# A change to a kernel

A Trainium2 kernel in Tile. Each change is traced through the code before it is run; then its result is given, and at the end why.

## The inputs

From the reference program:

~~~python
kernel_name = 'mk_conv_seq_d4_conv_nchw512_0ebaa5'
~~~

The reference program's inputs, by name, type and shape:

~~~text
x: float32 [8, 512, 32, 32]
L0_conv_gn_scale: float32 [512]
L0_conv_gn_bias: float32 [512]
L0_conv_qkv_w: float32 [1536, 512]
L0_conv_qkv_b: float32 [1536]
L0_conv_proj_w: float32 [512, 512]
L0_conv_proj_b: float32 [512]
L0_conv_inl_w: float32 [512, 512]
L0_conv_inl_b: float32 [512]
L1_conv_Wq: float32 [64, 512]
L1_conv_bq: float32 [64]
L1_conv_Wk: float32 [64, 512]
L1_conv_bk: float32 [64]
L1_conv_Wv: float32 [512, 512]
L1_conv_bv: float32 [512]
L2_conv_bias: float32 [512]
L2_conv_up_filter: float32 [12]
L2_conv_down_filter: float32 [12]
L3_conv_router_w: float32 [8, 512]
L3_conv_router_b: float32 [8]
L3_conv_w1: float32 [8, 128, 512, 1, 1]
L3_conv_w2: float32 [8, 128, 128, 3, 3]
L3_conv_w3: float32 [8, 512, 128, 1, 1]
L3_conv_g1: float32 [128]
L3_conv_b1: float32 [128]
L3_conv_m1: float32 [128]
L3_conv_v1: float32 [128]
L3_conv_g2: float32 [128]
L3_conv_b2: float32 [128]
L3_conv_m2: float32 [128]
L3_conv_v2: float32 [128]
L3_conv_g3: float32 [512]
L3_conv_b3: float32 [512]
L3_conv_m3: float32 [512]
L3_conv_v3: float32 [512]
~~~

## The kernel

This version passes the check below. Parts that the changes do not touch are left out, as marked.

~~~python
from contextlib import ExitStack, nullcontext
import concourse.bass as bass
import concourse.tile as tile
from concourse import mybir
from concourse.bass import ts
from concourse.masks import make_identity
from concourse._compat import with_exitstack
F32 = mybir.dt.float32
BF16 = mybir.dt.bfloat16
AF = mybir.ActivationFunctionType
ALU = mybir.AluOpType
AX = mybir.AxisListType
PSUM = bass.MemoryType.PSUM
DRAM = bass.MemoryType.DRAM
P = 128
B, C, H, W = 8, 512, 32, 32
S = H * W
CC = C // P
SC = S // P
HALF = 512
NH = 8
HD = C // NH
NE = 8
# ... lines 24 to 26 left out
QR = C // 2
WX = 2 * C + 9 * P
WU = 2 * C + 12 * P
NR = P // NE
NL = W // NE
WE = NE * WX
# ... lines 33 to 41 left out
def tile_sequence(ctx: ExitStack, tc: tile.TileContext, a: dict, out: bass.AP, shifted: bool):
    nc = tc.nc
    run = "s" if shifted else "u"
    const = ctx.enter_context(tc.tile_pool(name=f"const_{run}", bufs=1))
    big = ctx.enter_context(tc.tile_pool(name=f"big_{run}", bufs=7))
    work = ctx.enter_context(tc.tile_pool(name=f"work_{run}", bufs=2))
    small = ctx.enter_context(tc.tile_pool(name=f"small_{run}", bufs=4))
    spill = ctx.enter_context(tc.tile_pool(name=f"spill_{run}", bufs=1, space=DRAM))
    ps_sc = ctx.enter_context(tc.tile_pool(name=f"ps_sc_{run}", bufs=2, space=PSUM))
    ps_tp = ctx.enter_context(tc.tile_pool(name=f"ps_tp_{run}", bufs=2, space=PSUM))
    ps_mm = ctx.enter_context(tc.tile_pool(name=f"ps_mm_{run}", bufs=2, space=PSUM))
    def big_tile(name, shape):
        return big.tile(shape, F32, tag="big", name=name)
    def bank(pool=None, name="mm"):
        pool = pool or ps_mm
        return pool.tile([P, HALF], F32, tag="bank", name=name)
    def tmp(name, n=HALF):
        if n == HALF:
            return work.tile([P, n], F32, tag="half", name=name, bufs=4)
        return work.tile([P, n], F32, tag="tmp", name=name, bufs=6)
    def sums(name):
        return work.tile([P, S], F32, tag="sums", name=name, bufs=2)
# ... lines 64 to 100 left out
    def layer2_constants():
        both = big_tile("setup", [P, 2, S])
        setup, apart = both[:, 0, :], both[:, 1, :]
# ... lines 104 to 119 left out
        at_up_h = count("up_h", [[-2, W]], 5, 1)
# ... lines 121 to 128 left out
        def placed(name, idx, taps):
            n = idx.shape[1]
            t = scratch(f"placed_{name}", n)
            at = apart[:, 0 : n * NTAP].rearrange("p (n k) -> p n k", k=NTAP)
# ... lines 133 to 136 left out
            nc.vector.tensor_tensor(at, at, wide[1], ALU.mult)
            nc.vector.tensor_reduce(t, at, AX.X, ALU.add)
            return t
        def turned(name, op, t):
            rows, n = op.shape[1], t.shape[1]
# ... lines 142 to 146 left out
            ps = bank(ps_tp, f"turned_{name}")
            nc.tensor.transpose(ps[:, 0:rows], wide[0:rows, :], ident[0:rows, 0:rows])
            nc.vector.tensor_copy(op, ps[:, 0:rows])
        yield
        t = placed("up_h", at_up_h, taps_up)
        yield
        turned("up_h", up_h, t)
        yield
        t = placed("up_v", at_up_v, taps_up)
        yield
        turned("up_v", up_v, t)
        yield
        t = placed("dn_h", at_dn_h, taps_dn)
        yield
        turned("dn_h", dn_h, t)
        yield
        nc.vector.tensor_scalar_mul(dn_v, placed("dn_v", at_dn_v, taps_dn), SQRT2)
        yield
    across = [
        spill.tile([UP * H, QR], F32, name=f"across_{run}_{e}", tag=f"across_{e}") for e in range(2)
    ]
    back = [
        spill.tile([UP * H, QR], F32, name=f"back_{run}_{e}", tag=f"back_{e}") for e in range(2)
# ... lines 170 to 174 left out
    pooled = const.tile([P, CC, B], F32, name="pooled")
    router_w = const.tile([P, CC, NE], F32, name="router_w")
    router_b = const.tile([P, NE], F32, name="router_b")
    rw = const.tile([P, B, NE], F32, name="rw")
    blend = {
        "early": const.tile([P, B, NL], F32, name="blend_early"),
        "last": const.tile([P, 2, NR], F32, name="blend_last"),
    }
    nc.gpsimd.memset(blend["last"], 0.0)
    nc.gpsimd.memset(blend["early"], 0.0)
    here = {"last": ident.rearrange("p (g e) -> p g e", e=NE)}
    folded = const.tile([P, NL, NE], F32, name="folded")
    nc.vector.tensor_reduce(
        folded.rearrange("p l e -> p (l e)"), ident.rearrange("p (r k) -> p k r", k=W),
        AX.X, ALU.add,
    )
    here["early"] = folded
    mixed = {
        "early": spill.tile([P, WE], F32, name=f"mixed_{run}", tag="mixed"),
        "last": spill.tile([NR, WE], F32, name=f"mixed_last_{run}", tag="mixed_last"),
    }
    def mixed_of(b):
        if b == EARLY:
            return [(slice(0, P), mixed["last"].rearrange("g (p c) -> (g p) c", c=WX))]
        rows = [mixed["early"][W * r + NL * b : W * r + NL * b + NL, :] for r in range(4)]
        return [
            (slice(W * r, W * r + W), row.rearrange("g (p c) -> (g p) c", c=WX))
            for r, row in enumerate(rows)
        ]
    class Router:
        def __init__(self, first, n):
            self.images, self.n = slice(first, first + n), n
            self.name = f"{first}_{n}"
        def sums(self):
            n = self.n
            t = tmp(f"parts_{self.name}")[:, 0 : n * CC * NE]
            parts = t.rearrange("p (b c e) -> p b c e", b=n, c=CC)
            means = pooled[:, :, self.images].rearrange("p c b -> p b c")
            for c in range(CC):
                nc.vector.tensor_tensor(
                    parts[:, :, c, :], means[:, :, c].unsqueeze(2).to_broadcast([P, n, NE]),
                    router_w[:, c, :].unsqueeze(1).to_broadcast([P, n, NE]), ALU.mult,
                )
            nc.vector.tensor_add(parts[:, :, 0:2, :], parts[:, :, 0:2, :], parts[:, :, 2:4, :])
            self.parts = parts[:, :, 0, :]
            nc.vector.tensor_add(self.parts, self.parts, parts[:, :, 1, :])
        def logits(self):
            n, rw_b = self.n, rw[:, self.images, :]
            ps = ps_sc.tile([P, S], F32, tag="scores", name=f"router_{self.name}")
            nc.tensor.matmul(ps[:, 0 : n * NE], ones, self.parts, start=True, stop=True)
            for b in range(n):
                nc.vector.scalar_tensor_tensor(
                    rw_b[:, b, :], ps[:, ts(b, NE)], 1.0 / S, router_b, ALU.mult, ALU.add
# ... lines 228 to 233 left out
        def operator(self, which):
            for _ in self.operators(which):
                pass
        def operators(self, which):
            mask, to = here[which], blend[which]
            n = mask.shape[1]
            for b in range(self.n):
                t = tmp(f"here_{self.name}_{b}")[:, 0 : n * NE]
                t = t.rearrange("p (g e) -> p g e", e=NE)
                gate = rw[:, self.images, :][:, b, :].unsqueeze(1).to_broadcast([P, n, NE])
                nc.vector.tensor_tensor(t, mask, gate, ALU.mult)
                nc.vector.tensor_reduce(to[:, b, :], t, AX.X, ALU.add)
                yield
    PIECES = WE // HALF
    PER = -(-PIECES // 4)
    def counts(t):
        return [max(0, min(2, PER - 2 * t, PIECES - PER * c - 2 * t)) for c in range(4)]
    def load_experts(name, t):
        tile = big_tile(f"{name}_{t}", [P, 4, 2 * HALF])
        for c, n in enumerate(counts(t)):
            if n > 0:
                at = (PER * c + 2 * t) * HALF
                nc.sync.dma_start(tile[:, c, 0 : n * HALF], a["experts"][:, at : at + n * HALF])
        return tile
    def blend_early():
        op = blend["early"].rearrange("p b l -> p (b l)")
# ... lines 260 to 296 stand in the diff
        def load(t):
            tiles[t] = load_experts("last_experts", t)
        n_tiles = -(-PER // 2)
        load(0)
        yield
        for t in range(n_tiles):
            if t + 1 < n_tiles:
                load(t + 1)
            counted = counts(t)
            dst = tmp(f"mix_last_{t}", S)
            for i in range(2):
                if not counted[0] > i:
                    continue
                ps = bank(ps_tp, f"mix_last_{t}_{i}")
                last = 0
                for c in range(4):
                    if counted[c] > i:
                        nc.tensor.matmul(
                            ps[W * c : W * c + W, :], op, tiles[t][:, c, ts(i, HALF)],
                            start=True, stop=True,
                        )
                        last = W * c + W
                nc.scalar.copy(dst[0:last, ts(i, HALF)], ps[0:last, :])
                if i == counted[0] - 1:
                    for c in range(4):
                        n = counted[c] * HALF
                        at = (PER * c + 2 * t) * HALF
                        if n:
                            nc.sync.dma_start(
                                mixed["last"][:, at : at + n], dst[W * c : W * c + NR, 0:n]
                            )
                yield
    spilled = [spill.tile([C, S], F32, name=f"spill_{run}_{b}", tag=f"spill_{b}") for b in range(B)]
    def row_shifts(name, q, k, dst):
        neg_max = small.tile([P, SC], F32, tag="neg_max", name=f"neg_max_{name}")
        for ic in range(SC):
            ps = ps_sc.tile([P, S], F32, tag="scores", name=f"rows_{name}_{ic}")
# ... lines 334 to 338 left out
        ps = ps_sc.tile([P, S], F32, tag="scores", name=f"shift_{name}")
# ... lines 340 to 343 left out
    def scores_T(ps, k, q, shift):
        for r in range(2):
            nc.tensor.matmul(ps[r], k[r], q[r], start=True, stop=(shift is None))
        if shift is not None:
# ... lines 348 to 351 left out
    def channel_stats(b, x):
        stats = small.tile([P, CC, 2, 6], F32, tag="stats", bufs=1, name=f"stats_{b}")
        mv = small.tile([P, CC, 2], F32, tag="mv", bufs=2, name=f"mv_{b}")
        for cc in range(CC):
# ... lines 356 to 358 left out
            yield mv
# ... lines 360 to 369 left out
    def norm_factors(b, mv, made):
        mean_c, var_c = mv[:, :, 0], mv[:, :, 1]
        ps = ps_sc.tile([P, S], F32, tag="scores", name=f"gn_mean_{b}")
# ... lines 373 to 379 left out
        yield
        ps = ps_sc.tile([P, S], F32, tag="scores", name=f"gn_var_{b}")
        nc.tensor.matmul(ps[:, 0:CC], group_mean, dev, start=True, stop=True)
        mul = small.tile([P, CC], F32, tag="gmul", bufs=2, name=f"gmul_{b}")
        nc.scalar.activation(mul, ps[:, 0:CC], AF.Sqrt, bias=eps)
        nc.vector.reciprocal(mul, mul)
        nc.vector.tensor_mul(mul, mul, gn_scale)
        add = small.tile([P, CC], F32, tag="gadd", bufs=2, name=f"gadd_{b}")
        nc.vector.tensor_mul(add, mean, mul)
        nc.vector.tensor_sub(add, gn_bias, add)
        made.extend((mul, add))
        yield
    def group_norm(x, mul, add, eng):
        for cc in range(CC):
            at, by = x[:, cc, :], (mul[:, cc : cc + 1], add[:, cc : cc + 1])
            if eng is nc.vector:
                eng.tensor_scalar(at, at, *by, ALU.mult, ALU.add)
# ... lines 397 to 404 left out
    stored = {
        key: spill.tile([P, len(PARTS), 2, QR], F32, name=f"stored_{run}_{key}", tag=f"w_{key}")
        for key in ("q", "k", "v", "inl", "proj", "v1")
    }
    def weight(key, b):
        if not b:
            return weight_sums(key, *weight_quarters(key, tmp(f"raw_{key}", S)))
        t = wpool.tile([P, len(PARTS), 2, QR], F32, tag="w", name=f"w_{key}_{b}", bufs=3)
        nc.sync.dma_start(t, stored[key])
        return t
    def weight_quarters(key, raw):
        t = wpool.tile([P, len(PARTS), 2, QR], F32, tag="w", name=f"w_{key}_0", bufs=3)
        src = a["qkv_wT"][:, "qkv".index(key) * C :] if key in "qkv" else a[key + "_wT"]
        raw = raw.rearrange("p (a cc o) -> p a cc o", a=2, o=QR)
        a21, a22 = raw[:, 0], raw[:, 1]
        for dst, i, j in ((t[:, 0], 0, 0), (t[:, 1], 0, 1), (a21, 1, 0), (a22, 1, 1)):
            nc.sync.dma_start(
                dst, src[j * QR : j * QR + QR, i * QR : i * QR + QR].rearrange(
# ... lines 423 to 426 left out
    def weight_sums(key, t, a21, a22, held=None):
        if held is not None:
            for i in (3, 5, 2):
                nc.gpsimd.tensor_copy(t[:, i, 0, 0:1], held)
# ... lines 431 to 434 left out
        nc.gpsimd.tensor_scalar(t[:, 2], a22, -1.0, None, ALU.mult)
        nc.gpsimd.dma_start(stored[key], t)
        return t
    def first_sums(t, a21, a22, held):
        nc.vector.tensor_copy(t[:, 3, 0, 0:1], held)
# ... lines 440 to 450 left out
        at = ((0, 1), (7, 2), (6, 3), (5, 4))
# ... lines 452 to 455 left out
        operands = ((b12, b11), (b22, t[0][cc]), (b22, b12), (t[1][cc], b21))
# ... lines 457 to 463 left out
    def product(name, wt, src, sums_of, made, rows=False, within=None):
        banks = {"A": [bank(name=f"{name}_A{u}") for u in range(2)]}
        for key in "XY":
            two = ps_sc.tile([P, S], F32, tag="scores", name=f"{name}_{key}")
            banks[key] = [two[:, ts(u, HALF)] for u in range(2)]
        b11, b21, b22 = src[:, 0:2, 0:HALF], src[:, 2:4, 0:HALF], src[:, 2:4, HALF:S]
        order = (
            ("P1", "A", "A11", b11), ("C11", "A", "A12", b21), ("U2", "X", "S2", 1),
            ("U3", "X", "S3", 2), ("C22", "Y", "S1", 0), ("C21", "X", "-A22", 3),
            ("C12", "Y", "S4", b22),
        )
        for what, key, part, data in order:
            part = wt[:, PARTS.index(part)]
            if isinstance(data, int):
                data = sums_of[data]
            else:
                data = [data[:, cc] for cc in range(2)]
            opens = what in ("P1", "U2", "C22")
            steps = [(u, s, cc) for u in range(2) for s in range(2 if rows else 1) for cc in range(2)]
            if within is not None and what == "U2":
                steps.sort(key=lambda step: step[2])
            for u, s, cc in steps:
                ps = banks[key][u]
                if rows:
                    at = (2 * u + s) * P
                    dst, lhs, rhs = ps[:, ts(s, QR)], data[cc][:, at : at + P], part[:, cc]
                else:
                    dst, lhs, rhs = ps, part[:, cc, ts(u, P)], data[cc]
                nc.tensor.matmul(
                    dst, lhs, rhs, start=(opens and s == 0 and cc == 0),
                    stop=(cc == 1 and s == rows), skip_group_check=True,
                )
                if within is not None and what == "P1" and (u, cc) == (0, 1):
                    within()
            for u in range(2):
                made(what, u, banks[key][u])
            yield
    def all_of(gen):
        for _ in gen:
            pass
# ... lines 504 to 511 left out
    def in_turn(name, wt, src, sums_of, made, rows=False, two_pools=False):
        opened = 0
        terms = {
            "P1": ("A11", src[:, 0:2, 0:HALF]), "C11": ("A12", src[:, 2:4, 0:HALF]),
            "U2": ("S2", 1), "U3": ("S3", 2), "C22": ("S1", 0), "C21": ("-A22", 3),
            "C12": ("S4", src[:, 2:4, HALF:S]),
        }
        alternate = ("P1", "U2", "C11", "U3", "C22", "C21", "C12")
        opens = {"P1": "A", "U2": "X", "C22": "Y"}
        runs = {"P1": "A", "C11": "A", "U2": "X", "U3": "X", "C21": "X", "C22": "Y", "C12": "Y"}
        for u in range(2):
            banks = {}
            for what in alternate:
                part, data = terms[what]
                part = wt[:, PARTS.index(part)]
                if isinstance(data, int):
                    data = sums_of[data]
                else:
                    data = [data[:, cc] for cc in range(2)]
                if what in opens:
                    pool = (ps_mm, ps_tp)[opened % 2] if two_pools else ps_mm
                    opened += 1
                    banks[opens[what]] = bank(pool, f"{name}_{opens[what]}{u}")
                ps = banks[runs[what]]
                for s in range(2 if rows else 1):
                    for cc in range(2):
                        if rows:
                            at = (2 * u + s) * P
                            dst, lhs, rhs = ps[:, ts(s, QR)], data[cc][:, at : at + P], part[:, cc]
                        else:
                            dst, lhs, rhs = ps, part[:, cc, ts(u, P)], data[cc]
                        nc.tensor.matmul(
                            dst, lhs, rhs, start=(what in opens and s == 0 and cc == 0),
                            stop=(cc == 1 and s == rows), skip_group_check=True,
                        )
                made(what, u, ps)
                yield
    def channels(name, dst, bias, apart=False):
        keep = {}
        def made(what, u, ps):
            lo, hi = bias[:, u : u + 1], bias[:, u + 2 : u + 3]
            first, second = slice(0, HALF), slice(HALF, S)
# ... lines 554 to 561 left out
            else:
                at, add, term = {
# ... lines 564 to 569 left out
    def positions(name, dst, row=None, apart=False):
        keep = {}
        def made(what, u, ps):
# ... lines 573 to 584 left out
            second = first if row is None else two(keep["P1+"][u])
# ... lines 586 to 598 left out
            else:
                to, term = {
# ... lines 601 to 634 left out
    def residual(name, x):
        keep = {}
        def made(what, u, ps):
            x11, x12 = x[:, u, 0:HALF], x[:, u, HALF:S]
            x21, x22 = x[:, u + 2, 0:HALF], x[:, u + 2, HALF:S]
            lo, hi = proj_b[:, u : u + 1], proj_b[:, u + 2 : u + 3]
            if what == "P1":
                if u == 0:
                    keep["P1"] = pair_tmp(f"{name}_P1")
                nc.scalar.copy(keep["P1"][u], ps)
                return
            dst, add = {
                "C11": (x11, lo), "U2": (x12, lo), "U3": (x22, hi), "C21": (x21, hi),
                "C22": (x22, None), "C12": (x12, None),
            }[what]
            if add is None:
                nc.vector.tensor_add(dst, ps, dst)
            else:
                nc.vector.scalar_tensor_tensor(dst, ps, add, dst, ALU.add, ALU.add)
            t = keep["P1"][u]
            if what == "U2":
                nc.vector.tensor_add(x12, x12, t)
            elif what == "U3":
                lower = x[:, u + 2, :].rearrange("p (h n) -> p h n", h=2)
                nc.vector.tensor_add(
                    lower, lower, t.unsqueeze(1).to_broadcast([P, 2, HALF])
                )
        return made
# ... lines 663 to 676 left out
    def early_exp(b):
        early = small.tile([P, 1], F32, tag="early", bufs=1, name=f"early_{b}")
        tc.keep_in_program_order(nc.scalar.activation(early, eps, AF.Exp))
    def first_qkv(h, w):
# ... lines 681 to 690 left out
        q, parts = queries(0, h, t, w)
# ... lines 692 to 694 left out
        k, parts = keys(0, h, t, w)
        for _ in range(2):
# ... lines 697 to 700 left out
        v, parts = values(0, h, t, w)
# ... lines 702 to 712 left out
    def layer0(b, q, k, v, w):
        hf = big_tile(f"hf_{b}", [P, CC, S])
        rows = [slice(HD * r, HD * r + HD) for r in range(2)]
# ... lines 716 to 727 left out
        def scores(t):
            g, jc = divmod(t, SC)
            oc, sh = groups[g]
            apart = t == 1
# ... lines 732 to 734 left out
                pair = ps_sc.tile([P, S], F32, tag="scores", name=f"scores_{b}_{t}")
# ... lines 736 to 768 left out
            elif jc == SC - 1:
                nc.vector.scalar_tensor_tensor(
                    accs[g], accs[g], 1.0, e, ALU.mult, ALU.add,
                    accum_out=seen_sums[:, b, g : g + 1],
                )
        def weighted(t):
            g, jc = divmod(t, SC)
            oc, sh = groups[g]
            e = exps.pop(t)
            if jc == 0:
                pool = (ps_mm, ps_tp)[g % 2]
                avs[g] = [bank(pool, f"av_{b}_{g}_{r}") for r in range(2)]
            for r in range(2):
                for c in range(2):
                    nc.tensor.matmul(
                        avs[g][r][rows[c]], v[rows[r], jc, ts(2 * oc + c, HD)],
                        e[rows[r], ts(c, HALF)],
                        start=(jc == 0), stop=(jc == SC - 1),
                    )
            if jc == SC - 1:
                part = tmp(f"part_{b}_{g}", HALF)
                nc.scalar.copy(part, avs[g][0])
                nc.vector.tensor_add(hf[:, oc, ts(sh, HALF)], avs[g][1], part)
        def totalled(g):
            acc, ps = accs.pop(g), avs.pop(g)[0]
            for r in range(2):
                nc.tensor.matmul(
                    ps[rows[r]], ones[:, 0:HD], acc[:, ts(r, HALF)], start=True, stop=True
                )
            totals[g] = ps
            copies[g] = tmp(f"inv_{b}_{g}", HALF)
        def inverse(g, part):
            at = ts(part, QR)
            nc.vector.reciprocal(copies[g][:, at], totals[g][:, at])
        def scaled(g):
            oc, sh = groups[g]
            dst = hf[:, oc, ts(sh, HALF)]
# ... lines 806 to 821 left out
        def totalled_pair(g):
            ps = avs.pop(g)[0]
            del avs[g - 1]
            for r in range(2):
                for j, which in enumerate((g - 1, g)):
                    part = slice(HD * j + W * r, HD * j + W * r + W)
                    nc.tensor.matmul(
                        ps[part], ones[:, 0:W], accs[which][:, ts(r, HALF)], start=True, stop=True
# ... lines 830 to 832 left out
            copies[g] = tmp(f"inv_{b}_{g}", HALF)
        def widened(g):
            for j, which in enumerate((g - 1, g)):
                t = wide_inv[which] = tmp(f"wide_inv_{b}_{which}", HALF)
                for r in range(2):
                    src = copies[g][HD * j + W * r : HD * j + W * r + W, :]
                    for at in (HD * r, HD * r + W):
                        nc.sync.dma_start(t[at : at + W, :], src)
        def scaled_by(g):
            oc, sh = groups[g]
            dst = hf[:, oc, ts(sh, HALF)]
# ... lines 844 to 858 left out
        with tc.manual_schedule(engines={engines.PE, engines.DVE, engines.Activation}):
            router = iter(early_router() if b + 1 == B else ())
            for i in range(steps + lag):
                if i < steps:
                    scores(i)
                if i > 2:
                    next(router, None)
# ... lines 866 to 874 left out
            def last_total():
                quarter_sum(t_hf, hf, 0, (0, 1))
                for at in range(3):
                    closing(last_g, at)
                quarter_sum(t_hf, hf, 1, (0, 1))
                quarter_sum(t_hf, hf, 0, (2, 3))
                quarter_sum(t_hf, hf, 1, (2, 3))
            inner = product(
                name, w["inl"], hf, t_hf, inner_step(name, hf), within=last_total
            )
            for _ in range(2):
                next(inner)
            copied(last_g)
        x = load_x(b)
        operators = layer2_constants() if b == 0 else iter(())
        next(operators, None)
        mixing = iter(())
        if b + 1 == B:
            mixing = blend_early()
            next(mixing)
        all_of(inner)
        for it in (1, 2):
            t = quarter_sums(f"hf_{b}_{it}", hf)
            name = f"inl_{b}_{it}"
            parts = product(name, w["inl"], hf, t, inner_step(name, hf))
# ... lines 900 to 913 stand in the diff
            w["k"] = weight("k", b + 1)
        return x
    def layer1(b, x, w, x_next):
        qk = big_tile(f"qk1_{b}", [P, S + HALF])
        q, k = qk[:, 0:S], qk[:, S : S + HALF].rearrange("d (p j) -> d p j", j=P)
        rows = [slice(HD * r, HD * r + HD) for r in range(2)]
        t_x = quarter_sums(f"x_{b}", x)
        v = big_tile(f"v1_{b}", [P, SC, C])
        values = product(f"v1_{b}", w["v1"], x, t_x, positions(f"v1_{b}", v), rows=True)
        next(values)
        for sh in range(2):
            ps = bank(ps_tp, name=f"qk1_{b}_{sh}")
            project(ps, w["qk1"], 0, x, sh)
            keys = ps[HD:P, :].rearrange("d (p r j) -> d p r j", r=2, j=P)
            for r in range(2):
                dst = k[rows[r], 2 * sh : 2 * sh + 2, :]
                if r == 0:
                    nc.vector.tensor_scalar_add(q[rows[r], ts(sh, HALF)], ps[0:HD, :], qk1_b[0:HD, :])
                    nc.vector.tensor_scalar_add(dst, keys[:, :, r, :], qk1_b[HD:P, :])
                else:
                    nc.scalar.activation(
                        q[rows[r], ts(sh, HALF)], ps[0:HD, :], AF.Identity, bias=qk1_b[0:HD, :]
# ... lines 936 to 940 left out
        if shifted:
            shift = big_tile(f"shift_{b}", [P, S])
            row_shifts(
                f"{b}", [q[rows[r], :] for r in range(2)],
                [qk[rows[r], S : S + HALF] for r in range(2)],
# ... lines 946 to 950 left out
        def scores(t):
            sh, p = divmod(t, SC // 2)
            at = ts(sh, HALF)
            pool = (ps_tp, ps_mm)[t % 2]
            ps = [bank(pool, f"scores1_{b}_{t}_{r}") for r in range(2)]
            scores_T(
                ps, [k[rows[r], p, :] for r in range(2)], [q[rows[r], at] for r in range(2)],
# ... lines 958 to 968 left out
        def totals(sh):
# ... lines 970 to 972 left out
            ps = bank(ps_tp, f"total1_{b}_{sh}")
# ... lines 974 to 977 left out
            at = slice(4 * sh, 4 * sh + 4)
# ... lines 979 to 981 left out
        for _ in range(2):
            next(values)
        for first in range(0, SC, 2):
            for t in (first, first + 1):
                scores(t)
            next(values)
        all_of(values)
        if b + 1 < B:
# ... lines 990 to 993 left out
        for ic in range(SC):
            ps = bank(ps_tp, f"xT_{b}_{ic}")
# ... lines 996 to 1000 left out
        return (eT, v, inv, y), mv if b + 1 < B else None
    def weighted_rows(b, eT, v, inv, y):
        a11, a12, a21, a22 = (eT[i][:, 4 * j : 4 * j + 4, :] for i in range(2) for j in range(2))
        b11, b12, b21, b22 = (
            v[:, 4 * j : 4 * j + 4, ts(k, QR)] for j in range(2) for k in range(2)
# ... lines 1006 to 1010 left out
        def by_two(op, dst, one, two):
            for h in range(2):
                j = slice(2 * h, 2 * h + 2)
                op(dst[:, j], one[:, j], two[:, j])
        add, sub = nc.vector.tensor_add, nc.vector.tensor_sub
        banks = {}
        opens = {"P1": ("A", ps_mm), "U2": ("X", ps_tp), "C22": ("Y", ps_mm)}
        keep = {what: pair_tmp(f"av1_{b}_{what}") for what in ("P1", "U2", "U3")}
        def scaled(src, ic, col):
            for i in range(2):
                dst = y[:, ic + i, ts(col, QR)]
                nc.vector.scalar_tensor_tensor(
                    dst, src[:, ts(i, QR)], inv[:, ic + i : ic + i + 1], dst, ALU.mult, ALU.add
                )
        def made(what, u, ps):
            p1, u2, u3 = (keep[key][u] for key in ("P1", "U2", "U3"))
            if what == "P1":
                nc.scalar.copy(p1, ps)
            elif what == "C11":
                scaled(ps, 2 * u, 0)
            elif what == "U2":
                add(u2, ps, p1)
            elif what == "U3":
                add(u3, ps, p1)
            else:
                t, half, col = {"C12": (u2, 0, 1), "C22": (u3, 1, 1), "C21": (p1, 1, 0)}[what]
                add(t, ps, t)
                scaled(t, 4 * half + 2 * u, col)
        by_two(add, s1, a21, a22)
# ... lines 1040 to 1048 left out
        ):
            for u in range(2):
                if what in opens:
                    banks[key, u] = bank(opens[what][1], f"av1_{b}_{key}{u}")
                ps = banks[key, u]
                for s in range(2):
                    for j in range(4):
                        at = (2 * u + s) * P
                        nc.tensor.matmul(
                            ps[:, ts(s, QR)], left[:, j, at : at + P], right[:, j, :],
# ... lines 1059 to 1062 left out
                yield what, u
# ... lines 1064 to 1066 left out
    class Layer2:
        def __init__(self, b):
            self.b = b
            self.turned, self.back, self.fine = [None] * 2, [None] * 2, {}
            self.coarse = [None] * 2
        def wide(self, e, m, y, copy):
            b, at = self.b, ts(e, QR)
            pairs = [
                ps_sc.tile([P, S], F32, tag="scores", name=f"wide_{b}_{e}_{m}_{i}") for i in range(2)
            ]
            for h in range(2):
                ic = 4 * m + 2 * h
                for r in range(4):
                    part = slice(W * r, W * r + W)
                    nc.tensor.matmul(
                        pairs[r // 2][HD * h : HD * h + HD, ts(r % 2, HALF)], up_h[part, :],
                        y[part, ic : ic + 2, at],
                        start=True, stop=True,
                    )
            dst = across[e].rearrange("(c h k) n -> h c (k n)", h=2, k=16)
            for r in range(0, 4, 2):
                t = tmp(f"wide_{b}_{e}_{m}_{r}", S)
                copy[r // 2](t, pairs[r // 2])
                first = (8 * m + 2 * r) * QR
                for h in range(2):
                    nc.sync.dma_start(dst[h, :, first : first + S], t[HD * h : HD * h + HD, :])
        def turn(self, e):
            t = self.turned[e] = big_tile(f"turned_{self.b}_{e}", [P, 16, QR])
# ... lines 1095 to 1101 stand in the diff
            ]
            for s in range(2):
                for g in range(4):
                    part = slice(W * g, W * g + W)
                    first = 4 * i + 2 * s
                    nc.tensor.matmul(
                        pairs[g // 2][HD * s : HD * s + HD, ts(g % 2, HALF)], up_v[part, :],
                        self.turned[e][part, first : first + 2, :], start=True, stop=True,
                    )
# ... lines 1111 to 1119 stand in the diff
            sent = sums(f"sent_{self.b}_{n}")
            banks = [bank(ps_tp, f"dn_{self.b}_{n}_{s}") for s in range(2)]
            for g in range(4):
                for s in range(2):
                    part = slice(HD * s, HD * s + HD)
                    nc.tensor.matmul(
                        banks[s][W * g : W * g + W, :], dn_v[part, :],
                        fine[g // 2][part, ts(g % 2, HALF)], start=True, stop=True,
                    )
            for s in range(2):
                copy = nc.vector.tensor_copy if s and i % 2 else nc.scalar.copy
                copy(sent[:, ts(s, HALF)], banks[s])
            dst = back[e].rearrange("(r g j) n -> g r (j n)", g=4, j=16)
            for g in range(4):
                nc.sync.dma_start(
                    dst[g, :, ts(i, S)], sent[W * g : W * g + W, :]
                )
        def turn_back(self, e):
            t = self.back[e] = big_tile(f"back_{self.b}_{e}", [P, 16, QR])
# ... lines 1139 to 1141 left out
        def narrow(self, e, i):
            if i == 0:
                banks = [bank(ps_tp, f"narrow_{self.b}_{e}_{i}_{r}") for r in range(2)]
            else:
                pair = ps_sc.tile([P, S], F32, tag="scores", name=f"narrow_{self.b}_{e}_{i}")
                banks = [pair[:, ts(r, HALF)] for r in range(2)]
            if i == 0:
                self.coarse[e] = []
            t = tmp(f"narrow_{self.b}_{e}_{i}", S)
            self.coarse[e].append(t.rearrange("p (r i n) -> p r i n", r=2, i=2))
            for q in range(4):
                for r in range(2):
                    part = slice(HD * r, HD * r + HD)
                    first = 8 * i + q
                    nc.tensor.matmul(
                        banks[r][W * q : W * q + W, :], dn_h[part, :],
                        self.back[e][part, first : first + 5 : 4, :], start=True, stop=True,
                    )
            if i == 0:
                for r in range(2):
                    nc.vector.tensor_copy(t[:, ts(r, HALF)], banks[r])
            else:
                nc.vector.tensor_copy(t, pair)
        def channels(self, e, c, z=None):
            b, cc = self.b, 2 * e + c
            ps = ps_sc.tile([P, S], F32, tag="scores", name=f"zT_{b}_{cc}")
            for r in range(2):
                for i in range(2):
                    for k in range(2):
                        ic = 4 * r + 2 * i + k
                        nc.tensor.transpose(
                            ps[:, ts(ic, P)], self.coarse[e][i][:, r, k, ts(c, P)], ident
                        )
            t = tmp(f"z_{b}_{cc}", S) if z is None else z[:, cc, :]
# ... lines 1176 to 1195 stand in the diff
    def between(b, eT, v, inv, y, x, mv, w):
        two = Layer2(b)
        act = nc.scalar.copy
        with tc.manual_schedule(engines=hand):
            made = []
            factors = norm_factors(b + 1, mv, made)
            for what, u in weighted_rows(b, eT, v, inv, y):
                if (what, u) in (("P1", 1), ("U2", 0)):
                    next(factors)
                elif (what, u) == ("U2", 1):
                    if b == 0:
                        batch_norms()
# ... lines 1208 to 1218 left out
            q, parts = queries(b + 1, x, t, w)
            next(parts)
# ... lines 1221 to 1223 left out
            next(parts)
            two.wide(1, 0, y, (act, act))
            two.turn(1)
            all_of(parts)
            k, parts = keys(b + 1, x, t, w)
            v, value_parts = None, None
            def fill():
                nonlocal v, value_parts
                if next(parts, parts) is parts:
                    if v is None:
                        v, value_parts = values(b + 1, x, t, w)
                    next(value_parts)
            two.fine_passes(fill)
            for e in range(2):
                two.narrow(e, 0)
                two.narrow(e, 1)
                for _ in range(2):
                    next(value_parts)
                two.channels(e, 0)
                two.channels(e, 1)
                for _ in range(4 - 2 * e):
                    next(value_parts)
            all_of(value_parts)
            for key in ("inl", "proj", "v1"):
                w[key] = weight(key, b + 1)
        return q, k, v
    def last_across(b, chain, eT, v, inv, y):
        two = Layer2(b)
        act, dve = nc.scalar.copy, nc.vector.tensor_copy
        with tc.manual_schedule(engines=hand):
            zs[0] = load_z(0)
            for i in range(2):
                wts[i] = load_weights(i)
            for what, u in weighted_rows(b, eT, v, inv, y):
                if (what, u) == ("U3", 1):
                    two.wide(0, 0, y, (act, act))
                elif (what, u) == ("C22", 0):
                    two.wide(0, 1, y, (act, act))
                    two.turn(0)
            zs[1] = load_z(1)
            two.wide(1, 1, y, (act, dve))
# ... lines 1265 to 1270 stand in the diff
        def fill():
            nonlocal done
            next(chain, None)
# ... lines 1274 to 1280 stand in the diff
            for e in range(2):
                two.narrow(e, 0)
                two.narrow(e, 1)
                loads(e)
                for _ in range(2):
                    next(chain, None)
                two.channels(e, 0, z)
                two.channels(e, 1, z)
                for _ in range(4 - 2 * e):
                    next(chain, None)
            all_of(chain)
        return z
# ... lines 1293 to 1298 left out
    with tc.tile_pool(name=f"weights_{run}", bufs=1) as wpool:
        w = {}
        held = {"q": weight_quarters("q", tmp("raw_q", S))}
        raw = big_tile("raw_kv", [P, 2, S])
        for i, key in enumerate("kv"):
            held[key] = weight_quarters(key, raw[:, i, :])
        w["qk1"] = wpool.tile([P, CC, P], F32, name="w_qk1")
        for i, key in enumerate(("q1_wT", "k1_wT")):
# ... lines 1307 to 1314 left out
        for b in range(B):
            x = layer0(b, q, k, v, w)
            if b + 1 < B:
                x_next = load_x(b + 1)
            state, mv = layer1(b, x, w, x_next)
            if b + 1 < B:
                q, k, v = between(b, *state, x_next, mv, w)
            else:
                last = state
    pool3 = ctx.enter_context(tc.tile_pool(name=f"layer3_{run}", bufs=2))
    rim = pool3.tile([P, H + 2, W + 2], F32, bufs=1, name="rim")
    nc.gpsimd.memset(rim, 0.0)
    def load_weights(b):
        wt = pool3.tile([P, WU], F32, tag="weights", bufs=3, name=f"weights_{b}")
        u = wt[:, C : C + 12 * P].rearrange("p (y s o) -> p y s o", y=3, s=4)
        for dst, first, last in (
            (wt[:, 0:C], 0, C),
            (u[:, :, 0:3, :], C, C + 9 * P),
            (wt[:, C + 12 * P :], C + 9 * P, WX),
        ):
            for part, src in mixed_of(b):
                src = src[:, first:last]
                if first == C:
                    src = src.rearrange("p (y s o) -> p y s o", y=3, s=3)
                nc.sync.dma_start(dst[part], src)
        return wt
# ... lines 1341 to 1352 stand in the diff
        count = small.tile([P, 1], F32, tag="count", name="count")
        nc.vector.tensor_reduce(count, within, AX.X, ALU.add)
        columns = seen_sums.rearrange("p b g -> p (b g)")
        nc.vector.tensor_scalar(columns, columns, BOUND, None, ALU.is_le)
        count0 = small.tile([P, 1], F32, tag="count0", name="count0")
        nc.vector.tensor_reduce(count0, columns, AX.X, ALU.add)
        nc.vector.tensor_add(count, count, count0)
        return count
    def within_bound(count):
        ps = bank(ps_tp, "within")
        nc.tensor.matmul(ps[0:1, 0:1], count, ones[:, 0:1], start=True, stop=True)
        redo = small.tile([P, 1], mybir.dt.int32, tag="redo", name="redo")
        nc.vector.tensor_scalar(redo[0:1, :], ps[0:1, 0:1], P * (HALF + B * 2 * NG) - 0.5, None, ALU.is_lt)
        return redo
    def c1(b, g):
        ps = bank(ps_tp, name=f"c1_{b}_{g}")
        project(ps, wts[b][:, 0:C].rearrange("p (cc o) -> p cc o", o=P), 0, zs[b], g)
        inner_rim(b, g, ps)
    def inner_rim(b, g, ps):
        nc.scalar.activation(
            rim[:, 1 + 16 * g : 17 + 16 * g, 1 : W + 1],
            ps.rearrange("p (h w) -> p h w", w=W),
            AF.Relu, bias=bn[0][1], scale=bn[0][0],
        )
    def spread(b):
        d = [rim[:, :, k : k + W - 1 : 2] for k in range(4)]
        t = pool3.tile([P, 4, (H + 2) * W // 2], F32, tag="spread", bufs=1, name=f"spread_{b}")
        to = [t[:, i, :].rearrange("p (h w) -> p h w", w=W // 2) for i in range(4)]
        nc.vector.tensor_add(to[1], d[1], d[2])
        nc.vector.tensor_sub(to[3], d[3], d[1])
        nc.vector.tensor_sub(to[2], d[2], d[1])
        nc.vector.tensor_sub(to[0], d[0], d[2])
# ... lines 1385 to 1393 left out
    def c3(b, h2):
        z = zs[b]
        banks = []
        for oc in range(CC):
            if oc == 2:
                banks.append([bank(ps_tp, f"c3_{b}_{oc}_{i}") for i in range(2)])
            else:
                pair = ps_sc.tile([P, S], F32, tag="scores", name=f"c3_{b}_{oc}")
                banks.append([pair[:, ts(i, HALF)] for i in range(2)])
                banks[oc].append(pair)
        def multiply(oc, i, part=0, parts=1):
            at, n = C + 12 * P + oc * P, HALF // parts
            nc.tensor.matmul(
                banks[oc][i][:, ts(part, n)], wts[b][:, at : at + P],
                h2[:, ts(i, HALF)][:, ts(part, n)], start=True, stop=True,
            )
        def finish(oc, part=0, parts=1):
            scale, bias = bn[2][0][:, oc : oc + 1], bn[2][1][:, oc : oc + 1]
            n = S // parts
            dst = z[:, oc, ts(part, n)]
            apart = dst.rearrange("p (n i) -> p i n", i=2)
            if oc == 2:
                for i in (1, 0):
                    nc.vector.scalar_tensor_tensor(
                        apart[:, i], banks[oc][i], scale, apart[:, i], ALU.mult, ALU.add
                    )
            else:
                pair = banks[oc][2].rearrange("p (i n) -> p i n", i=2)
                nc.vector.scalar_tensor_tensor(
                    apart, pair[:, :, ts(part, n // 2)], scale, apart, ALU.mult, ALU.add
# ... lines 1424 to 1432 left out
        for oc in (2, 3):
            parts = 2 if b + 1 == B and oc == 3 else 1
            for part in range(parts):
                for i in (1, 0):
                    multiply(oc, i, part, parts)
                finish(oc, part, parts)
    def first(b, g):
        ps = bank(name=f"c1_{b}_{g}")
        src = wts[b][:, 0:C].rearrange("p (cc o) -> p cc o", o=P)
        for cc in range(CC):
# ... lines 1443 to 1445 left out
            if cc == 1:
                yield
# ... lines 1448 to 1450 left out
        yield
    def second(b):
        main, odd = (bank(name=f"c2_{b}_{i}") for i in range(2))
        one, two = tmp(f"one_{b}"), tmp(f"two_{b}")
        h2 = tmp(f"h2_{b}", S)
        c2(b, main, 1, True, False)
        nc.scalar.copy(one, main)
        yield
        c2(b, odd, 3, True, True)
        yield
        c2(b, main, 2, False, False)
        nc.scalar.copy(two, main)
        nc.vector.scalar_tensor_tensor(one, one, 2.0, two, ALU.mult, ALU.subtract)
        nc.vector.tensor_add(one, odd, one)
        yield
        nc.scalar.activation(h2[:, ts(1, HALF)], one, AF.Relu, bias=bn[1][1], scale=bn[1][0])
        c2(b, main, 0, False, True)
        nc.scalar.activation(h2[:, ts(0, HALF)], main, AF.Relu, bias=bn[1][1], scale=bn[1][0])
        transform_weights(b + 1)
        yield
        def closed(oc):
            dst = zs[b][:, oc, :]
            nc.scalar.activation(dst, dst, AF.Relu, bias=bn[2][1][:, oc : oc + 1])
            nc.sync.dma_start(out[b, ts(oc, P), :], dst)
        for oc in range(CC):
            scale = bn[2][0][:, oc : oc + 1]
            apart = zs[b][:, oc, :].rearrange("p (n i) -> p i n", i=2)
            at = C + 12 * P + oc * P
            for i in (1, 0):
                ps = bank(name=f"c3_{b}_{oc}_{i}")
                nc.tensor.matmul(
                    ps, wts[b][:, at : at + P], h2[:, ts(i, HALF)], start=True, stop=True
                )
                nc.vector.scalar_tensor_tensor(
                    apart[:, i], ps, scale, apart[:, i], ALU.mult, ALU.add
                )
            if oc:
                closed(oc - 1)
            yield
        closed(CC - 1)
    LEAN = 2
    def lean_images():
        transform_weights(0)
        yield from first(0, 0)
# ... lines 1495 to 1501 left out
    chain = lean_images()
    two = last_across(B - 1, chain, *last)
    mixing = blend_last()
# ... lines 1505 to 1565 left out
def _layout(inp):
# ... lines 1567 to 1597 left out
    experts = np.concatenate([w1, w2, w3], axis=2).reshape(NR, NE, NE, WX)
# ... lines 1599 to 1621 left out
~~~

## The check

Each version is built for the chip and then run in the instruction-level simulator with its race detector on. The run must end, and the outputs must be finite and agree with the reference within bounds. A version can fail by a data race, a semaphore race, a deadlock, NaN or inf, wrong values, a read of memory that it has not written, or a refusal by the build. The simulator fills memory that was never written with NaN and refuses most reads of bytes that still belong to an earlier tile. Tile gives a tile its slot at its first write; tiles of one tag take their slots in the order in which the code first writes them, while other ready work may be reordered; a deadlock over slots is found when the kernel is built.

## Change 1, to the kernel above

~~~diff
--- before.py
+++ after.py
@@ -260,37 +260,33 @@
         rows, n_tiles, ahead = EARLY * NL, -(-PER // 2), 3
         tiles = {t: load_experts("experts", t) for t in range(ahead)}
         yield
+        stores = mixed["early"].rearrange("(r w) n -> w r n", w=W)
         for t in range(n_tiles):
             counted = counts(t)
-            dst = [tmp(f"mix_{t}_{r}", S) for r in range(4)]
             for i in range(counted[0]):
-                pairs = [
-                    ps_sc.tile([P, S], F32, tag="scores", name=f"mix_{t}_{i}_{p}") for p in range(2)
-                ]
-                banks = [pairs[r // 2][:, ts(r % 2, HALF)] for r in range(4)]
-                last = W * sum(n > i for n in counted)
-                for r in range(4):
-                    for c in range(4):
-                        if counted[c] > i:
+                for h in range(2):
+                    banks = [bank(ps_tp, f"mix_{t}_{i}_{h}_{p}") for p in range(2)]
+                    held = [c for c, n in enumerate(counted) if n > i]
+                    for r in range(4):
+                        for c in held:
                             nc.tensor.matmul(
-                                banks[r][W * c : W * c + W, :], op[W * r : W * r + W, :],
-                                tiles[t][W * r : W * r + W, c, ts(i, HALF)],
+                                banks[r // 2][W * c : W * c + W, ts(r % 2, QR)],
+                                op[W * r : W * r + W, :],
+                                tiles[t][W * r : W * r + W, c, ts(2 * i + h, QR)],
                                 start=True, stop=True,
                             )
-                for r in range(4):
-                    nc.scalar.copy(dst[r][0:last, ts(i, HALF)], banks[r][0:last, :])
-                if i == counted[0] - 1:
-                    for r in range(4):
-                        for c, n in enumerate(counted):
-                            at = (PER * c + 2 * t) * HALF
-                            if n:
-                                (nc.gpsimd if c % 2 else nc.sync).dma_start(
-                                    mixed["early"][W * r : W * r + rows, at : at + n * HALF],
-                                    dst[r][W * c : W * c + rows, 0 : n * HALF],
-                                )
-                    if t + ahead < n_tiles:
+                    for p in range(2):
+                        dst = tmp(f"mix_{t}_{i}_{h}_{p}")
+                        nc.scalar.copy(dst[0 : W * len(held), :], banks[p][0 : W * len(held), :])
+                        for c in held:
+                            at = (PER * c + 2 * t + i) * HALF + h * QR
+                            (nc.gpsimd if c % 2 else nc.sync).dma_start(
+                                stores[0:rows, 2 * p : 2 * p + 2, at : at + QR],
+                                dst[W * c : W * c + rows, :].rearrange("w (r n) -> w r n", r=2),
+                            )
+                    if i == counted[0] - 1 and h == 1 and t + ahead < n_tiles:
                         tiles[t + ahead] = load_experts("experts", t + ahead)
-                yield
+                    yield
     def blend_last():
         op = blend["last"].rearrange("p b g -> p (b g)")
         tiles = {}
@@ -900,14 +896,15 @@
             for i, _ in enumerate(parts):
                 for _ in range(2 if i < 4 else 0):
                     next(operators, None)
+                if i < 6:
+                    next(mixing, None)
         all_of(operators)
         if b + 1 < B:
             w["q"] = weight("q", b + 1)
         t = quarter_sums(f"hf_{b}_3", hf)
-        if b + 1 < B:
-            all_of(product(f"proj_{b}", w["proj"], hf, t, residual(f"proj_{b}", x)))
-        else:
-            for _ in in_turn(f"proj_{b}", w["proj"], hf, t, residual(f"proj_{b}", x)):
+        parts = product(f"proj_{b}", w["proj"], hf, t, residual(f"proj_{b}", x))
+        for i, _ in enumerate(parts):
+            if i < 6:
                 next(mixing, None)
         all_of(mixing)
         if b + 1 < B:
@@ -1095,7 +1092,7 @@
             src = across[e].rearrange("(j p) n -> p j n", p=P)
             for i in range(4):
                 nc.sync.dma_start(t[:, ts(i, 4), :], src[:, ts(i, 4), :])
-        def up(self, e, i, apart=False):
+        def up(self, e, i):
             n = 4 * e + i
             pairs = [
                 ps_sc.tile([P, S], F32, tag="scores", name=f"up_{self.b}_{n}_{p}") for p in range(2)
@@ -1111,9 +1108,7 @@
             fine = self.fine[n] = [tmp(f"fine_{self.b}_{n}_{p}", S) for p in range(2)]
             for ps, t in zip(pairs, fine):
                 nc.scalar.mul(t, ps, 0.2)
-                if not apart or t is fine[0]:
-                    nc.vector.tensor_max(t, ps, t)
-            return lambda: nc.vector.tensor_max(fine[1], pairs[1], fine[1])
+                nc.vector.tensor_max(t, ps, t)
         def down(self, e, i):
             n = 4 * e + i
             fine = self.fine.pop(n)
@@ -1176,20 +1171,17 @@
             nc.scalar.activation(t, ps, AF.Copy, accum_out=pooled[:, cc, b : b + 1])
             if z is None:
                 nc.sync.dma_start(spilled[b][ts(cc, P), :], t)
-        def fine_passes(self, fill, apart=False):
+        def fine_passes(self, fill):
             order = [(e, i) for e in range(2) for i in range(4)]
             for n in range(len(order) + 1):
-                second = None
                 if n < len(order):
-                    second = self.up(*order[n], apart)
+                    self.up(*order[n])
                 if n:
                     e, i = order[n - 1]
                     self.down(e, i)
                     if i == 3:
                         self.turn_back(e)
                 fill()
-                if apart and second is not None:
-                    second()
                 fill()
     engines = mybir.EngineType
     hand = {engines.PE, engines.DVE, engines.Activation, engines.SP}
@@ -1265,6 +1257,7 @@
             next(chain)
             two.wide(1, 0, y, (act, dve))
             two.turn(1)
+            next(chain)
         return two
     def last_rows(two, chain, loads):
         done = 0
@@ -1274,7 +1267,7 @@
             done += 1
             loads(done)
         with tc.manual_schedule(engines=hand):
-            two.fine_passes(fill, apart=True)
+            two.fine_passes(fill)
     def last_columns(b, two, chain, loads):
         with tc.manual_schedule(engines=hand):
             z = big_tile(f"z_{b}", [P, CC, S])
@@ -1341,12 +1334,10 @@
     def transform_weights(b):
         u = wts[b][:, C : C + 12 * P].rearrange("p (y s o) -> p y s o", y=3, s=4)
         g0, g1, g2, even = (u[:, :, i, :] for i in range(4))
-        nc.gpsimd.tensor_add(even, g0, g2)
-        nc.gpsimd.tensor_scalar(even, even, 0.5, None, ALU.mult)
-        nc.gpsimd.tensor_scalar(g1, g1, 0.5, None, ALU.mult)
-        nc.gpsimd.tensor_sub(even, even, g1)
-        nc.gpsimd.tensor_add(g1, g1, g1)
-        nc.gpsimd.tensor_add(g1, g1, even)
+        nc.scalar.mul(g1, g1, 0.5)
+        nc.vector.tensor_add(even, g0, g2)
+        nc.vector.scalar_tensor_tensor(even, even, 0.5, g1, ALU.mult, ALU.subtract)
+        nc.vector.scalar_tensor_tensor(g1, g1, 2.0, even, ALU.mult, ALU.add)
     def out_of_bounds():
         within = tmp("within")
         nc.vector.tensor_scalar(within, seen, BOUND, None, ALU.is_le)
~~~

### Trace

1. Hunks, in order.
- `blend_early`: the two `ps_sc` pairs become two `ps_tp` banks per (t, i, h). Matmul outputs become [32, 256] at `ts(r % 2, QR)`. `dst` moves from tag "tmp" to tag "half". Stores go through the view `stores`. One yield per h.
- `layer0` tail: `next(mixing, None)` is added inside the inl products. The proj of the last image uses `product` instead of `in_turn`.
- `Layer2.up` and `fine_passes`: `apart` and the deferred `tensor_max` are removed.
- `last_across`: one more `next(chain)`.
- `last_rows`: calls `fine_passes(fill)`.
- `transform_weights`: six GpSimd ops become one ScalarE op and three VectorE ops on `wts[b]`.

2. Constants. C=512, QR=256, WX=1024+1152=2176, WE=17408, PIECES=34, PER=9, n_tiles=5, NL=4. `mixed_of` treats b == EARLY as the last image; its definition is left out. With EARLY=7, rows=28. `counts(t)`: t=0..2 give [2,2,2,2]. t=3 gives min(2,3,34-27-6=1) for c=3, so [2,2,2,1]. t=4 gives [1,1,1,0]. Pieces total 24+7+3=34, equal to PIECES. There are 9 values of (t,i), so 18 yields after the first. The drivers supply 6+6+6=18 calls, and `all_of(mixing)` ends the generator.

3. Coverage of the stores. `at = (PER*c + 2t + i)*HALF + h*QR`. First trip (t=0,i=0,h=0): c=0..3 give 0, 4608, 9216, 13824. Middle trip (t=3,i=0,h=1,c=3): 33*512+256=17152, ending at 17408=WE. For t=3,i=1 `held`=[0,1,2]. Last trip (t=4,i=0,h=1,c=2): 26*512+256=13568, ending at 13824, where c=3 begins. `stores[w, r, n]` is row 32r+w. Bank p holds r=2p in columns 0:256 and r=2p+1 in 256:512, which matches `"w (r n) -> w r n"` against `2*p : 2*p+2`. The source `ts(2*i+h, QR)` is column 512i+256h of the tile, matching `at`. `held` is always a prefix, so `0 : W*len(held)` covers only written partitions, with both column halves written. Indexing gives the same bytes as before.

4. Written-bits. Every matmul has `start=True, stop=True`. The r=1 matmul clears the bits of bank 0 in quadrant c, including those set by r=0. The Trainium skill, "PSUM — Partial Sum Buffer", states that such a matmul clears bits and leaves data, and it allows several such single matmuls in one bank when nothing accumulates. The r=0 data survives for `nc.scalar.copy`.

5. Row tiles and banks. The operands are `op[W*r : W*r+W, :]` and `tiles[t][W*r : W*r+W, ...]`, starting at partitions 0, 32, 64, 96. The Trainium skill, "TensorE: Matmul & The Clock Gate", states that the row position comes from where the operands start in SBUF, and that matmuls on distinct row groups run concurrently. So r is the row tile. Before the change, `banks[r]` was `pairs[r // 2][:, ts(r % 2, HALF)]`: 512 fp32 = 2 KiB each, four different banks for four row tiles. After the change, trip (0,0,0) issues:
- r=0, c=0..3: bank 0, quadrants 0..3, bytes 0:1024
- r=1, c=0..3: bank 0, quadrants 0..3, bytes 1024:2048
- r=2 and r=3: the same pattern in bank 1.

Do two row tiles write one bank × quadrant with nothing holding them apart? r=0,c=0 and r=1,c=0 both write bank 0, quadrant 0, four instructions apart. r=0,c=3 and r=1,c=3 do likewise in quadrant 3. Each streams 256 columns, about 107 ns warm, against tile start offsets of a few ns. The bytes are disjoint, so no data dependency joins them, and no other engine's access to the bank stands between them: the copy comes after all 16 matmuls. Two TensorE instructions get queue order only, which fixes start and end order and does not prevent overlap. The Trainium skill, "PSUM — Partial Sum Buffer", states that different row tiles may not access one bank at the same time, that software must synchronise them, and that such writes into one bank × quadrant raise the collision error. No printed line adds a wait between r=0 and r=1. This is a PSUM bank conflict, on every trip, including the last, where `held`=[0,1,2].

The unchanged code keeps this rule visibly: `wide` uses `pairs[r // 2][..., ts(r % 2, HALF)]`, one bank per row tile, and `down` uses `banks[s]`.

6. Slots while mixing runs inside `product`. `product` holds 2 `ps_mm` banks and both `ps_sc` slots from U2 and C22 onwards. Mixing now takes only `ps_tp`, 2 slots. Each mix step writes and copies out both banks within the step, so both free. `operators` uses `ps_tp` only for b == 0, and mixing runs only for b == 7. Tag "half" has 4 slots. A mix step takes 2, each released by its own store DMAs, which need no data but the copy's. `residual` keeps `pair_tmp`, whose definition is left out, as is `inner_step`. Even with 2 held, the mix tiles cycle through the other 2.

7. Tag "big", 7 slots. Loads come at the end of t=0 (mix step 4) and t=1 (step 8), now during the inl products. Live then: hf, x, the sum tile of the running inl product and three expert tiles; q, k, v have had their last readers in the attention loop. `tiles[3]` is issued after the last matmul on `tiles[0]`, so that slot frees without depending on later work. No cycle shows. `op` is read earlier than before. Its writers are the memset and `operators("early")`, driven by `router` in the attention loop, earlier in program order. Whether the router is exhausted there is left out.

8. `up` without `apart`: `nc.scalar.mul(t, ps, 0.2)` then `tensor_max(t, ps, t)` has one PSUM input and writes both halves before `down` pops `fine`. The removed lambda carried no wait of its own; its `ps_sc` slot now frees earlier.

9. Extra `next(chain)` has no default. The chain has `first` and `second` stages to follow, and `last_columns` still drains it with `all_of(chain)`. It shifts the chain one stage ahead of `loads(done)`, so `wts[b+1]` or `zs[b]` could be wanted before loading. `lean_images` lines 1495 to 1501 and the `loads` functions are left out, so this is not decided.

10. `transform_weights`. New: g1'=g1/2; even=(g0+g2)/2−g1/2; g1=2·g1'+even=(g0+g1+g2)/2. Old: the same two results. `even` (s=3, not loaded) is first written by `tensor_add`. All operands are in SBUF from partition 0, with 2 free dims and immediate scalars. The ScalarE-to-VectorE dependency on g1 is a read-after-write on one tile and is tracked.

11. Weighing. Step 5 finds unordered TensorE writes from row tiles 0 and 1 (and 2 and 3) into one bank, on every schedule, first met in the inl products of image 7. Step 9 leaves an open point that could stop the build, but no printed line shows it. Indices, slots and algebra close. The forecast is a failure by PSUM bank conflict in `blend_early`.

Verdict before the run: it fails with a data race (chance of passing: 10 in 100).

### Result

The version failed with a data race.

~~~text
PsumBankConflict: PSUM bank conflict (core 0): PE WRITE(mix_0_0_0_0_17540) and the earlier PE WRITE(mix_0_0_0_0_17540) both use PSUM bank 4, partitions 0-31, and nothing orders them: the earlier instruction is PE instruction #9149 and engine PE is only synchronized with PE instructions through #9136. PSUM collision: two Tensor Engine matmuls from different row tiles (stationary operands at SBUF partitions 0 and 32, tiling mode 32x32) write the same PSUM bank quadrant (partitions 0-31 and 0-31) without ordering. The PE array runs different row tiles of one tiling mode concurrently; on trn2 this is NRT error 1004 (PSUM_COLLISION) at 4 or more fp32 columns per matmul and silently wrong sums at 1-2 columns.
Prior Instruction I-17542 :  PE Matmult wait:S[DMAHW7_49]>=1552 out=[dt.float32@mix_0_0_0_0_17540_set:[[512, 32], [1, 256]]] in=[dt.float32@experts_0_17461_set:[[4096, 32], [1, 256]], dt.float32@blend_early_128_set:[[32, 32], [1, 32]]] start_tensor_calc=True stop_tensor_calc=True tile_size=(32, 32) tile_position=(0, 0) 
Current Instruction I-17546 :  PE Matmult out=[dt.float32@mix_0_0_0_0_17540_set+256:[[512, 32], [1, 256]]] in=[dt.float32@experts_0_17461_set+131072:[[4096, 32], [1, 256]], dt.float32@blend_early_128_set+1024:[[32, 32], [1, 32]]] start_tensor_calc=True stop_tensor_calc=True tile_size=(32, 32) tile_position=(32, 0) 
~~~

## Trying a fix

Step 5 found it: PE #9149, stationary at partition 32, meets I-17542 from partition 0 in bank 4, partitions 0-31, tile mix_0_0_0_0. Each row tile needs its own bank; with two `ps_tp` slots, `h` must select a row pair instead of a column half.

~~~diff
--- before.py
+++ after.py
@@ -261,5 +261,4 @@
         tiles = {t: load_experts("experts", t) for t in range(ahead)}
         yield
-        stores = mixed["early"].rearrange("(r w) n -> w r n", w=W)
         for t in range(n_tiles):
             counted = counts(t)
@@ -268,10 +267,11 @@
                     banks = [bank(ps_tp, f"mix_{t}_{i}_{h}_{p}") for p in range(2)]
                     held = [c for c, n in enumerate(counted) if n > i]
-                    for r in range(4):
+                    for p in range(2):
+                        r = 2 * h + p
                         for c in held:
                             nc.tensor.matmul(
-                                banks[r // 2][W * c : W * c + W, ts(r % 2, QR)],
+                                banks[p][W * c : W * c + W, :],
                                 op[W * r : W * r + W, :],
-                                tiles[t][W * r : W * r + W, c, ts(2 * i + h, QR)],
+                                tiles[t][W * r : W * r + W, c, ts(i, HALF)],
                                 start=True, stop=True,
                             )
@@ -280,8 +280,9 @@
                         nc.scalar.copy(dst[0 : W * len(held), :], banks[p][0 : W * len(held), :])
                         for c in held:
-                            at = (PER * c + 2 * t + i) * HALF + h * QR
+                            at = (PER * c + 2 * t + i) * HALF
+                            first = W * (2 * h + p)
                             (nc.gpsimd if c % 2 else nc.sync).dma_start(
-                                stores[0:rows, 2 * p : 2 * p + 2, at : at + QR],
-                                dst[W * c : W * c + rows, :].rearrange("w (r n) -> w r n", r=2),
+                                mixed["early"][first : first + rows, at : at + HALF],
+                                dst[W * c : W * c + rows, :],
                             )
                     if i == counted[0] - 1 and h == 1 and t + ahead < n_tiles:
~~~

Bank `p` now takes only row tile `2 * h + p`, and the next `h` reuses its slot after the ScalarE copy, which follows the earlier matmuls. The stores cover 28 rows by 512 columns for each row group, the same bytes as before. Two banks, two "half" tiles and 18 yields per run are unchanged, so slots should still close. The extra `next(chain)` of step 9 and left-out lines are the remaining risk, and a small one. Chance of passing: 88 in 100.

The patched version passed the check.

The pass confirms one bank per row tile in the simulator; the patched version was not run on a chip. The patch cures the fault and gives up the 256-column halves and paired stores. `product` holds both slots of `ps_mm` from P1 to C11. "PE #9149, stationary at partition 32" is false: #9149 is I-17542, at partition 0. "`h` must select" overstates: a wait between the row tiles that share a bank would also keep the rule. "18 yields" omits the first, making 19. "28 rows" rests on left-out EARLY.

## Why change 1 failed

The deciding rule stands in the Trainium skill, "PSUM — Partial Sum Buffer": different row tiles of one tiling mode run concurrently and may not write one bank quadrant unsynchronised, even on disjoint columns. At 256 columns per matmul a chip would raise error 1004; no chip run was made. Before the change, `pairs[r // 2][:, ts(r % 2, HALF)]` protected these lines by giving each row tile a whole bank.

The trace in hindsight. Step 5 decided it, by the real cause. Steps 2, 6, 7 and 9 rested on left-out lines: EARLY=7, `pair_tmp` and `inner_step`, the router's progress and the attention loop's last readers, `lean_images` and `loads`. The build accepted the failing version, so no slot deadlock arose (steps 6 and 7). The patched version keeps the extra `next(chain)` of step 9, the shorter `fine_passes` of step 8 and the algebra of step 10, and it passed, so the check found no fault in those parts. The 256-column stores of step 3 remain untested: the failing run stopped in the first mix step, and the patch replaced them with stores of 512 columns.

To carry over. When a change repacks the PSUM outputs of matmuls whose operands start at different 32-partition rows, list bank and quadrant for each row tile. Two row tiles of one tiling mode in one bank quadrant collide even on disjoint columns, unless a wait or an explicit drain stands between them.
